# A change to a kernel

A Trainium2 kernel in raw Bass. Each change is traced through the code before it is run; then its result is given, and at the end why.

## The inputs

From the reference program:

~~~python
kernel_name = 'mk_gnn_preln_d4_gnn_r32_c1ab6c'
~~~

The reference program's inputs, by name, type and shape:

~~~text
x: float32 [3125, 128]
src: int32 [103125]
dst: int32 [103125]
edge_type_8: int32 [103125]
L0_gnn_W_root: float32 [128, 128]
L0_gnn_W_rel: float32 [128, 128]
L0_gnn_b_rel: float32 [128]
L0_gnn_gamma: float32 [128]
L0_gnn_beta: float32 [128]
L1_gnn_W_self0: float32 [128, 128]
L1_gnn_W_neigh0: float32 [128, 128]
L1_gnn_b0: float32 [128]
L1_gnn_W_self1: float32 [128, 128]
L1_gnn_W_neigh1: float32 [128, 128]
L1_gnn_b1: float32 [128]
L2_gnn_W_src: float32 [128, 128]
L2_gnn_b_src: float32 [128]
L2_gnn_W_dst: float32 [128, 128]
L2_gnn_b_dst: float32 [128]
L2_gnn_att: float32 [8, 16]
L2_gnn_bias_out: float32 [128]
L2_gnn_ln_gamma: float32 [128]
L2_gnn_ln_beta: float32 [128]
L3_gnn_w1: float32 [8, 128, 128]
L3_gnn_sl1: float32 [128, 128]
L3_gnn_b1: float32 [128]
L3_gnn_w2: float32 [8, 128, 128]
L3_gnn_sl2: float32 [128, 128]
L3_gnn_b2: float32 [128]
~~~

## The kernel

This version passes the check below. Parts that the changes do not touch are left out, as marked.

~~~python
from contextlib import ExitStack
import concourse.bass as bass
from concourse import mybir
F32 = mybir.dt.float32
I32 = mybir.dt.int32
F16 = mybir.dt.float16
B16 = mybir.dt.bfloat16
ALU = mybir.AluOpType
ACT = mybir.ActivationFunctionType
AX = mybir.AxisListType
ENG = mybir.EngineType
P = 128
N = 3125
E = 103125
NT = -(-N // P)
NP = NT * P
LAST = N - (NT - 1) * P
ET = -(-E // P)
U = 13
IT = ET // U
PARTS = ((0, 3), (3, 6), (6, 9), (9, 11), (11, U))
W = 4096 + P
PAIRS = 33
PW = PAIRS * P
PIECES = 2 * ET
PT = U
# ... lines 27 to 29 left out
HEADS = 8
HD = P // HEADS
RW = P + HEADS
# ... lines 33 to 38 left out
LASTFIRST = NP - P
# ... lines 40 to 42 left out
KT = 7
# ... lines 44 to 57 left out
assert PIECES <= PT * P and N + ET + P - 1 <= PW and ET % U == 0 and ET * P >= E and CH * 4 <= 2048
class Lane:
    def __init__(self, eng, sem):
        self.eng, self.sem, self.n = eng, sem, 0
    def after(self, *marks):
        if self.n:
            self.eng.wait_ge(self.sem, self.n)
        for sem, n in marks:
            self.eng.wait_ge(sem, n)
        return self.eng
    def need(self, *marks):
        for sem, n in marks:
            self.eng.wait_ge(sem, n)
        return self.eng
    def did(self, ins):
        ins.then_inc(self.sem, 1)
        self.n += 1
        return (self.sem, self.n)
    def now(self):
        return (self.sem, self.n)
class Dma:
    def __init__(self, sem):
        self.sem, self.n = sem, 0
    def did(self, ins):
        ins.then_inc(self.sem, 16)
        self.n += 16
        return (self.sem, self.n)
    def now(self):
        return (self.sem, self.n)
def build(nc, a, out):
    with ExitStack() as ctx:
        def sem(name):
            return ctx.enter_context(nc.semaphore(name))
        def sb(name, shape, dt=F32):
            return ctx.enter_context(nc.sbuf_tensor(name, shape, dt))
        V = Lane(nc.vector, sem("s_dve"))
        A = Lane(nc.scalar, sem("s_act"))
        T = Lane(nc.tensor, sem("s_pe"))
        G = Lane(nc.gpsimd, sem("s_pool"))
# ... lines 97 to 106 left out
        X = sb("X", [P, NT, P])
        H = sb("H", [P, NT, P])
        trio = sb("trio", [P, 3 * NP])
# ... lines 110 to 112 left out
        invdeg = trio[:, 2 * NP:3 * NP]
        pairs = trio[:, 0:PW]
        srcs = sb("srcs", [P, ET + U], I32)
        relidx = sb("relidx", [P, ET + U], I32)
        rel = sb("rel", [P, ET + U])
        d0 = sb("d0", [P, ET + U + 1], I32)
        d0row = sb("d0row", [1, IT + 1, 16], I32)
        offrow = sb("offrow", [1, IT + 1, 16], I32)
        pairrow = sb("pairrow", [1, IT + 1, 16], I32)
        pieceidx = sb("piece_column", [P, PT], I32)
        pieced = sb("piece_dst", [P, PT], I32)
        paircol = sb("pair_column", [P, PAIRS])
        below = {n: sb("tiles_" + n, [P, PAIRS]) for n in ("begun", "ended")}
        pairrel = sb("pair_node", [P, PAIRS])
        attw = sb("att_product", [P, P])
        pairoff = sb("pair_place", [1, PAIRS], I32)
        iota_i = sb("iota_i", [P, P], I32)
        iota = sb("iota", [P, P])
        ident = sb("ident", [P, P])
        ones = sb("ones", [P, P])
        zeros = sb("zeros", [P, 512], F16)
        Wt = {n: sb("w_" + n, [P, P]) for n in ("L0_rel", "L0_root", "L1_s0", "L1_n0", "L1_s1", "L1_n1",
                                                "L3_sl1", "L3_sl2")}
        wrel = sb("wrel", [P, R, P])
        bcol = {n: sb("c_" + n, [P, 1]) for n in ("L0_b_rel", "L0_gamma", "L0_beta",
                                                    "L3_b1", "L3_b2")}
        bfull = {n: sb("f_" + n, [P, P]) for n in ("L1_b0", "L1_b1", "L2_bias_out",
# ... lines 140 to 158 stand in the diff
        s_in = Dma(sem("s_in"))
        s_x = Dma(sem("s_x"))
        s_par = Dma(sem("s_par"))
        mz = V.did(V.after().memset(X[:, NT - 1, :], 0.0))
        V.did(V.after().memset(srcs[:, ET:ET + U], 0))
        V.did(V.after().memset(rel[:, ET:ET + U], 0.0))
        V.did(V.after().memset(relidx[:, ET:ET + U], 0))
        d0z = V.did(V.after().memset(d0[:, ET:ET + U + 1], 0))
        V.did(V.after().memset(zeros[:, :], 0.0))
        onz = V.did(V.after().memset(ones[:, :], 1.0))
        dense = ExitStack()
        def tmp(stack, name, shape, dt=F32):
            return stack.enter_context(nc.sbuf_tensor(name, shape, dt))
        los = tmp(dense, "edge_lo", [P, EPOCHS, STEPS_OF], F16)
        cells = tmp(dense, "edge_cell", [P, EPOCHS, STEPS_OF], F16)
        iota_lo = tmp(dense, "iota_lo", [P, P, STEPS_OF], F16)
# ... lines 175 to 181 stand in the diff
        windowrow = tmp(dense, "windowrow", [1, WINDOWS], I32)
        early = ExitStack()
        srow = tmp(early, "src_rows", [P, KT, P], I32)
        drow = tmp(early, "dst_rows", [P, KT, P], I32)
        dlast = tmp(early, "dst_last", [P, ET], I32)
        hi_i = tmp(early, "hi_i", [P, 2, KT, P], I32)
        digits = tmp(early, "digits", [P, 4, KT, P], B16)
        lower = tmp(early, "tiles_below", [P, KT * ET], B16)
        past = tmp(early, "blocks_past", [P, KT, STEPS], B16)
# ... lines 191 to 195 left out
        pid_i = tmp(early, "pid_i", [P, KT], I32)
        pid = tmp(early, "pid", [P, KT])
        first_d = tmp(early, "block_first", [P, KT])
        starts = tmp(early, "block_starts", [P, KT])
# ... lines 200 to 206 left out
        s_tabin.did(nc.sync.dma_start(dlast[:, :], a["dst_last"].to_broadcast([P, ET])))
# ... lines 208 to 211 left out
        s_x.did(nc.sync.dma_start(X[:, 0:NT - 1, :], a["x"][0:(NT - 1) * P, :].rearrange("(t p) d -> p t d", p=P)))
        s_x.did(nc.sync.dma_start(X[0:LAST, NT - 1, :], a["x"][(NT - 1) * P:N, :]))
        raw = {"L1_s0": a["L1_gnn_W_self0"], "L1_n0": a["L1_gnn_W_neigh0"],
               "L1_s1": a["L1_gnn_W_self1"], "L1_n1": a["L1_gnn_W_neigh1"]}
        wraw = {n: invdeg[:, j * P:(j + 1) * P] for j, n in enumerate(raw)}
        for n, src in raw.items():
            s_par.did(nc.sync.dma_start(wraw[n], src))
        for dst, k in ((Wt["L0_rel"], "L0_gnn_W_rel"), (Wt["L0_root"], "L0_gnn_W_root"),
                       (w_sd[:, 0:P], "L2_gnn_W_src"), (w_sd[:, RW:RW + P], "L2_gnn_W_dst"),
# ... lines 221 to 226 left out
        s_par.did(nc.sync.dma_start(bfull["L2_att"][:, :],
                                    a["L2_gnn_att"].rearrange("h (a c) -> a (h c)", a=1).to_broadcast([P, P])))
        for dst, k in ((bfull["L1_b0"], "L1_gnn_b0"), (bfull["L1_b1"], "L1_gnn_b1"),
                       (b_sd[:, 0:P], "L2_gnn_b_src"), (b_sd[:, RW:RW + P], "L2_gnn_b_dst"),
                       (bfull["L2_bias_out"], "L2_gnn_bias_out"), (bfull["L2_ln_gamma"], "L2_gnn_ln_gamma"),
                       (bfull["L2_ln_beta"], "L2_gnn_ln_beta")):
            s_par.did(nc.sync.dma_start(dst[:, :], a[k].rearrange("(a d) -> a d", a=1).to_broadcast([P, P])))
        s_in.did(nc.sync.dma_start(srcs[:, 0:ET], a["src_col"]))
        s_in.did(nc.sync.dma_start(relidx[:, 0:ET], a["type_col"]))
        s_in.did(nc.sync.dma_start(rel[:, 0:ET].bitcast(I32), a["dst_col"]))
        s_in.did(nc.sync.dma_start(d0[:, 0:ET], a["dst_first"].to_broadcast([P, ET])))
        s_in.did(nc.sync.dma_start(pieced[:, :], a["piece_col"]))
        pio = G.did(G.after().iota(pid_i[:, :], pattern=[[P, KT]], base=0, channel_multiplier=1))
# ... lines 240 to 245 left out
        paired = G.did(G.after().iota(pairrow[:, :, :], pattern=[[U, IT + 1], [1, 16]], base=0, channel_multiplier=0))
        G.did(G.after().iota(pieceidx[:, :], pattern=[[P, PT]], base=0, channel_multiplier=1))
# ... lines 248 to 251 left out
        G.did(G.after().tensor_tensor(seg[:, :, 1, 1:P], dstf[:, :, 1:P], dstf[:, :, 0:P - 1], ALU.subtract))
        G.did(G.after().tensor_scalar(seg[:, :, 0, :], seg[:, :, 1, :], 1.0, -BIG, ALU.min, ALU.mult))
        G.did(G.after().tensor_scalar(seg[:, :, 1, :], seg[:, :, 1, :], 1.0, -1.0, ALU.min, ALU.mult))
# ... lines 255 to 257 left out
        G.did(G.after().tensor_tensor(twice, twice, dstf, ALU.subtract))
        G.did(G.after().tensor_scalar(twice, twice, 1.0, 1.0, ALU.min, ALU.add))
        relled = G.did(G.after().tensor_tensor(relf, dstf[:, :, :],
                                               dstf[:, :, 0:1].to_broadcast([P, KT, P]), ALU.subtract))
# ... lines 262 to 278 left out
        V.did(V.after().scalar_tensor_tensor(out=starts[:, :], in0=starts[:, :], scalar=float(ET - 1), in1=pid[:, :],
                                             op0=ALU.min, op1=ALU.add))
# ... lines 281 to 295 left out
        V.did(V.after().scalar_tensor_tensor(out=digits[:, 0], in0=hi_i[:, 0], scalar=-float(P), in1=srow[:, :, :],
                                             op0=ALU.mult, op1=ALU.add))
# ... lines 298 to 335 left out
        V.did(V.after().scalar_tensor_tensor(out=step, in0=step, scalar=float(512 - SLOTS // 4 * CELLS), in1=jr,
                                             op0=ALU.mult, op1=ALU.add))
# ... lines 338 to 347 left out
        V.did(V.after(dsts).scalar_tensor_tensor(out=quarters(rels), in0=quarters(bs[:, :]), scalar=-float(WD),
                                                 in1=bank[:, 4:8, 0:QUARTER], op0=ALU.mult, op1=ALU.add))
        V.did(V.after().tensor_scalar(inside, rels, 0.0, None, ALU.is_ge))
        V.did(V.after().scalar_tensor_tensor(out=inside, in0=rels, scalar=float(WD), in1=inside,
                                             op0=ALU.is_lt, op1=ALU.mult))
        V.did(V.after(looked).scalar_tensor_tensor(out=quarters(rels), in0=bank[:, 0:4, 0:QUARTER], scalar=float(WD),
                                                   in1=quarters(rels), op0=ALU.mult, op1=ALU.add))
# ... lines 355 to 420 left out
        def join_moments(lo, hi):
            (me, se), (mo, so) = ((halves_of[:, lo:hi, j], halves_of[:, lo:hi, j + 1]) for j in (1, 4))
            twice_mean, diff, var = (st[n][:, lo:hi] for n in ("sum", "diff", "var"))
# ... lines 424 to 431 left out
            return V.did(V.after().scalar_tensor_tensor(out=st["shift"][:, lo:hi], in0=twice_mean, scalar=-0.5,
                                                        in1=st["rstd"][:, lo:hi], op0=ALU.mult, op1=ALU.mult))
        def relu_tiles(tiles):
            for t in tiles:
                m = A.did(nc.scalar.activation(H[:, t, :], X[:, t, :], ACT.Relu, bias=st["shift"][:, t:t + 1],
                                               scale=st["rstd"][:, t:t + 1]))
# ... lines 438 to 550 left out
        wiped = [G.did(nc.gpsimd.memset(filled[j][:, :], 0.0)) for j in (0, 1)]
        ehot_n, estep_n, ebuilt_n, eout_n = sem("s_epoch_hots"), sem("s_epoch_steps"), sem("s_epoch_built"), sem("s_epoch_out")
        s_adj = sem("s_adj_stored")
        def compare_epochs():
            V.after()
            for e in range(EPOCHS):
# ... lines 557 to 560 left out
                nc.vector.tensor_tensor(hot_cell[e % 2][:, :, :],
                                        iota_cell[:, :].unsqueeze(1).to_broadcast([P, STEPS_OF, CELLS]),
                                        cells[:, e, :].unsqueeze(2).to_broadcast([P, STEPS_OF, CELLS]),
                                        ALU.is_equal).then_inc(ehot_n, 1)
        def count_edges():
            T.need(stepped, A.now())
            for e in range(EPOCHS):
                half = sums[:, (e % 2) * 2048:(e % 2 + 1) * 2048]
# ... lines 569 to 591 left out
        def move_out():
            A.need(stepped)
            for w in range(WINDOWS):
# ... lines 595 to 597 left out
                if w < 2:
                    nc.scalar.wait_ge(*wiped[w])
                else:
                    nc.scalar.wait_ge(s_adj, 16 * (w - 1))
                for g in range(GROUP):
# ... lines 603 to 606 left out
                    nc.scalar.activation(
                        filled[w % 2][:, bass.ds(at[g], SLOTS * CELLS)].rearrange("p (a c) -> p a c", a=4),
                        bank[:, (e % 2) * 4:(e % 2) * 4 + 4, 0:SLOTS // 4 * CELLS], ACT.Copy).then_inc(eout_n, 1)
# ... lines 610 to 708 left out
                V.did(V.after(s_par.now()).tensor_tensor(attw[:, :], part[:, 0:P], bfull["L2_att"][:, :], ALU.mult))
# ... lines 710 to 752 left out
        mean, var = bn_all[:, 0:1], bn_all[:, 1:2]
# ... lines 754 to 757 left out
        V.did(V.after().tensor_tensor(bn["scale"][:, :], bn["rstd"][:, :], bcol["L0_gamma"][:, :], ALU.mult))
        V.did(V.after().scalar_tensor_tensor(out=bn["shift"][:, :], in0=mean, scalar=-1.0, in1=bn["scale"][:, :],
                                             op0=ALU.mult, op1=ALU.mult))
        m = V.did(V.after().tensor_tensor(bn["shift"][:, :], bn["shift"][:, :], bcol["L0_beta"][:, :], ALU.add))
# ... lines 762 to 764 left out
        for b, tiles in groups():
            m = A.did(nc.scalar.activation(cols_of(HT, tiles), cols_of(B1T, tiles), ACT.Relu, bias=bn["shift"][:, 0:1],
                                           scale=bn["scale"][:, 0:1]))
# ... lines 768 to 772 left out
            if tiles[-1] in (15, NT - 1):
# ... lines 774 to 776 left out
        h = relu_and_turn(16, NT, joined[1])
# ... lines 778 to 782 left out
        pair_i = B1T[:, NP - PAIRS:NP].bitcast(I32)
        G.need(h)
        G.did(G.after().iota(edge_of["begun"].bitcast(I32), pattern=[[1, ET]], base=0, channel_multiplier=0))
        numbered = G.did(G.after().iota(pair_i, pattern=[[P, PAIRS]], base=0, channel_multiplier=1))
        nc.sync.wait_ge(*h)
        s_one = Dma(sem("s_scale_ones"))
        for lo, n in ((0, P), (P, P), (2 * P, PW * HEADS // P - 2 * P)):
            s_one.did(nc.sync.dma_start(scale_t.rearrange("(a b) h -> a (b h)", b=P // HEADS)[lo:lo + n, :], ones[0:n, :]))
        s_tab.did(nc.sync.dma_start(xd_t[NP:NP + P, 0:P], ones[:, :]))
        s_tab.did(nc.sync.dma_start(xd_t[NP:NP + P, P:RW], ones[:, 0:HEADS]))
        s_last = Dma(sem("s_tile_last"))
        s_last.did(nc.sync.dma_start(edge_of["ended"].bitcast(I32), a["dst_last"].to_broadcast([P, ET])))
        T.need(h)
        drained = aggregate((6, 0, 1, 2, 3, 4, 5), 0, H, [A.now(), A.now()], keep_mean, after=while_first)
        mean = V.now()
# ... lines 798 to 808 left out
        T.need(mean)
        V.need(T.now())
        done = []
        for g in range(0, NT + 4, 4):
            tiles = list(range(g, min(g + 4, NT)))
            if tiles:
                b, m = products(tiles, "L1_n0", "L1_s0")
                last_evac[b] = m = plus_row(H, bfull["L1_b0"])(pb[b][:, 0:len(tiles) * P], tiles, m)
# ... lines 817 to 819 left out
        V.did(V.after(T.now()).tensor_tensor(X[:, :, :], X[:, :, :],
                                             bfull["L1_b1"][:, :].unsqueeze(1).to_broadcast([P, NT, P]), ALU.add))
# ... lines 822 to 835 left out
        tabled = V.now()
        A.need(T.now())
        joined = [join_moments(0, 21)]
        next_rows(summed_tiles[-1], kept[-1])
# ... lines 840 to 856 stand in the diff
        heads = tmp(attend, "tile_heads", [U, HEADS, U])
        firsts = tmp(attend, "segment_begins", [KH, P])
# ... lines 859 to 873 stand in the diff
            for t in tiles:
                b = 2 + t % 2
                T.need(*([last_row[b]] if b in last_row else []))
                m = T.did(nc.tensor.matmul(pb[b][:, 0:2 * RW], HT[:, t * P:(t + 1) * P], w_sd[:, :], start=True, stop=True))
                last_row[b] = m = plus_row(both, b_sd)(pb[b][:, 0:2 * RW], [t], m)
            if tiles[-1] in stores:
                lo, hi = stores[tiles[-1]], tiles[-1] + 1
                nc.sync.wait_ge(*m)
                for table, cols in ((xs_t, slice(0, RW)), (xd_t, slice(RW, 2 * RW))):
# ... lines 883 to 896 left out
        V.did(V.after().tensor_tensor(pairnode[:, :], paircol[:, :], below["begun"][:, :], ALU.subtract))
        m = V.did(V.after().tensor_scalar(pairnode[:, :], pairnode[:, :], 1.0, None, ALU.add))
        T.need(m, A.now())
        t = T.did(nc.tensor.matmul(pb[2][:, 0:PAIRS], ones[0:1, :], pairnode[0:1, :], start=True, stop=True))
        V.did(V.after().tensor_tensor(whole[:, :], below["begun"][:, :], below["ended"][:, :], ALU.subtract))
        V.did(V.after().tensor_scalar(whole[:, :], whole[:, :], 1.0, None, ALU.is_equal))
        V.did(V.after(t).tensor_scalar(pairrel[:, :], pb[2][:, 0:PAIRS], float(LASTFIRST), None, ALU.min))
        V.did(V.after().tensor_tensor(pairrel[:, :], pairnode[:, :], pairrel[:, :], ALU.subtract))
        V.did(V.after().scalar_tensor_tensor(out=pairrel[:, :], in0=pairrel[:, :], scalar=1.0, in1=whole[:, :],
                                             op0=ALU.add, op1=ALU.mult))
        V.did(V.after().tensor_scalar(pairrel[:, :], pairrel[:, :], 1.0, None, ALU.subtract))
        placed = places_of(pairoff[0:1, :], pairnode[0:1, :])
        nc.sync.wait_ge(*T.now())
# ... lines 910 to 920 stand in the diff
        edge_n, lt_n, bt_n, num_n = sem("s_edge_sums"), sem("s_logitsT"), sem("s_alphaT"), sem("s_weighted_sums")
        rl_n, exp_n, out_n = sem("s_positive"), sem("s_exponentials"), sem("s_sums_out")
        mul_n, lg_n, hotT_n, hot_n = sem("s_times_att"), sem("s_logits"), sem("s_hotT"), sem("s_hot")
# ... lines 924 to 930 stand in the diff
        def gather_round_rows():
            nc.gpsimd.wait_ge(*tables_stored)
            for r in range(IT):
                if r >= RING:
                    nc.gpsimd.wait_ge(msg_n, r - RING + 1)
                for c, (lo, hi) in enumerate(PARTS):
                    for k in range(lo, hi):
                        t = r * U + k
                        nc.gpsimd.indirect_dma_start(
                            rows[r % RING][:, k * RW:(k + 1) * RW], None, xs_t[:, :],
                            bass.IndirectOffsetOnAxis(ap=srcs[:, t:t + 1], axis=0)).then_inc(s_rows[r % RING][c], 16)
        def load_round(r):
# ... lines 943 to 952 stand in the diff
                nc.sync.dma_start(win[r % 2][:, k * RW:(k + 1) * RW], xd_t[bass.ds(first[k], P), :]).then_inc(s_win[r % 2], 16)
            if r > 1:
                nc.sync.wait_ge(flag_n, r - 1)
            nc.sync.dma_start(flags[:, r % 2, :], seg_tile[r * U:(r + 1) * U, :]).then_inc(s_flag[r % 2], 16)
        def store_ends(lo, hi):
            nc.sync.wait_ge(alpha_n, hi)
            for h in range(HEADS):
                s_ends.did(nc.sync.dma_start(piece_t[h, lo * U:hi * U, :].rearrange("(i k) s -> k i s", k=U),
                                             ends[h * U:(h + 1) * U, lo:hi, :]))
        def feed_rounds():
            nc.sync.wait_ge(*s_seg.now())
            nc.sync.wait_ge(*tables_stored)
            for r in range(IT):
                load_round(r)
                if r - 1 in STORED[1:-1]:
                    store_ends(STORED[STORED.index(r - 1) - 1], r - 1)
            store_ends(STORED[-2], IT)
        def add_part(r, c):
# ... lines 971 to 977 stand in the diff
            nc.tensor.wait_ge(s_rows[r % RING][c], 16 * (hi - lo) * (r // RING + 1))
            nc.tensor.matmul(pb[2 + q % 2][:, 0:(hi - lo) * RW], ident[:, :],
# ... lines 980 to 991 stand in the diff
                             start=True, stop=True).then_inc(flag_n, 1)
        def turn_logits(r):
            nc.tensor.wait_ge(lg_n, NPARTS * (r + 1))
# ... lines 995 to 1017 stand in the diff
                    sum_messages(r - 1, 3)
                    sum_messages(r - 1, 4)
            turn_alphas(IT - 1)
            for c in range(NPARTS):
                sum_messages(IT - 1, c)
        def sum_messages(r, c):
            q = NPARTS * r + c
            if c == 0:
                nc.tensor.wait_ge(hot_n, r + 1)
                nc.tensor.wait_ge(msg_n, r + 1)
            if q > 1:
                nc.tensor.wait_ge(out_n, (q - 2) // NPARTS * U + PARTS[(q - 2) % NPARTS][1])
            lo, hi = PARTS[c]
            for k in range(lo, hi):
                m = nc.tensor.matmul(pb[6 + q % 2][:, (k - lo) * P:(k - lo + 1) * P], msg[:, k * P:(k + 1) * P],
                                     hot[r % 2][:, k * P:(k + 1) * P], start=True, stop=True)
            m.then_inc(num_n, 1)
        def positive_part(r, c):
            lo, hi = PARTS[c]
            q = NPARTS * r + c
            nc.scalar.wait_ge(edge_n, q + 1)
            if r:
                nc.scalar.wait_ge(lg_n, q - NPARTS + 1)
            ev = pb[2 + q % 2][:, 0:(hi - lo) * RW].rearrange("p (k d) -> p k d", d=RW)
            nc.scalar.activation(line[:, :].rearrange("p (h k) -> p k h", k=U)[:, lo:hi, :], ev[:, :, P:RW], ACT.Copy)
            nc.scalar.activation(rl[:, c, 0:(hi - lo) * P].rearrange("p (k d) -> p k d", d=P), ev[:, :, 0:P],
                                 ACT.Relu, scale=0.8).then_inc(rl_n, 1)
        def put_sums(r, c, at):
            lo, hi = PARTS[c]
            q = NPARTS * r + c
            nc.scalar.wait_ge(num_n, q + 1)
            for k in range(lo, hi):
                if r or k:
                    nc.scalar.wait_ge(out_n, r * U + k)
                nc.scalar.activation(pairs[:, bass.ds(at[k], P)], pb[6 + q % 2][:, (k - lo) * P:(k - lo + 1) * P],
                                     ACT.Copy).then_inc(out_n, 1)
        def move_rounds():
            A.need(wiped)
            positive_part(0, 0)
            positive_part(0, 1)
            for r in range(IT + 1):
                if r:
                    at = nc.values_load_multi_w_load_instructions(
                        pairrow[0:1, r - 1, 0:U], engines=(ENG.Activation,), min_val=0, max_val=PW - P,
                        skip_runtime_bounds_check_because="made on the chip from the tiles' first nodes")[1]
                if r < IT:
                    nc.scalar.wait_ge(flag_n, r + 1)
                    nc.scalar.activation(firsts[:, :], pb[5][0:KH, 0:P], ACT.Copy).then_inc(first_n, 1)
                    for c in range(2, NPARTS):
                        positive_part(r, c)
                if r:
                    put_sums(r - 1, 0, at)
# ... lines 1070 to 1075 stand in the diff
                    positive_part(r + 1, 0)
                if r:
                    put_sums(r - 1, 2, at)
                if r + 1 < IT:
                    positive_part(r + 1, 1)
# ... lines 1081 to 1096 stand in the diff
            nc.vector.wait_ge(mul_n, q + 1)
            nc.vector.tensor_reduce(lgs[:, :].rearrange("p (h k) -> p k h", k=U)[:, lo:hi, :],
                                    lv.rearrange("p (k h c) -> p k h c", h=HEADS, c=HD), AX.X, ALU.add).then_inc(lg_n, 1)
        def messages(r):
            nc.vector.wait_ge(bt_n, r + 1)
            av = pb[4][:, P:P + KH].rearrange("p (h k) -> p k h", k=U).unsqueeze(3).to_broadcast([P, U, HEADS, HD])
            nc.vector.tensor_tensor(msg.rearrange("p (k h c) -> p k h c", h=HEADS, c=HD),
                                    rows[r % RING].rearrange("p (k d) -> p k d", d=RW)[:, :, 0:P]
                                    .rearrange("p k (h c) -> p k h c", c=HD),
                                    av, ALU.mult).then_inc(msg_n, 1)
        def softmax_of_round(r):
            done = 6 * r
            fl = pb[5][0:KH, 0:SEG]
            finishes, keeps, times = (fl[:, j * P:(j + 1) * P] for j in (1, 2, 3))
            back = slice(None, None, -1)
            logitsT = pb[4][0:KH, 0:P]
            nc.vector.wait_ge(lt_n, r + 1)
            nc.vector.wait_ge(first_n, r + 1)
            nc.vector.tensor_tensor_scan(top[:, :], firsts[:, :], logitsT, -BIG, ALU.add, ALU.max).then_inc(scan_n, 1)
            nc.vector.wait_ge(scan_n, done + 1)
            nc.vector.tensor_tensor_scan(top[:, back], finishes[:, back], top[:, back], -BIG, ALU.add,
                                         ALU.max).then_inc(scan_n, 1)
# ... lines 1119 to 1128 stand in the diff
            nc.vector.tensor_tensor_scan(den[:, :], keeps, ex[:, :], 0.0, ALU.mult, ALU.add).then_inc(scan_n, 1)
            nc.vector.wait_ge(scan_n, done + 4)
# ... lines 1131 to 1145 stand in the diff
            own = pd[:, 1:PIECES + 1]
            V.did(V.after(s_pd.now()).tensor_tensor(keeps, own, pd[:, 0:PIECES], ALU.is_equal))
            V.did(V.after().tensor_tensor(finishes, own, pd[:, 2:PIECES + 2], ALU.is_equal))
            V.did(V.after().tensor_scalar(begins, keeps, 1.0, BIG, ALU.subtract, ALU.mult))
            V.did(V.after().tensor_scalar(finishes, finishes, 1.0, BIG, ALU.subtract, ALU.mult))
            V.did(V.after().memset(single, 1.0))
            odd = [v.rearrange("h (t s) -> h t s", s=2)[:, :, 1] for v in (single, keeps)]
            V.did(V.after().tensor_tensor(odd[0], odd[0], odd[1], ALU.subtract))
            for r in range(IT + 1):
                if r < IT:
                    logits_part(r, 0)
                if r:
                    messages(r - 1)
# ... lines 1159 to 1166 stand in the diff
        weigh_rounds()
        add_edges()
        move_rounds()
        padded = trio[0:HEADS, PW:PW + PT * P]
        share = padded[:, 0:PIECES]
        local, peak = (work[0:HEADS, HOTS + PW + j * PT * P:HOTS + PW + j * PT * P + PIECES] for j in (0, 1))
        totals = work[0:HEADS, RING * U * RW:RING * U * RW + PT * P]
        weight = total = totals[:, 0:PIECES]
        piece = work[0:HEADS, RING * U * RW:RING * U * RW + 4 * ET].rearrange("h (t s) -> h t s", s=4)
        phot = work[:, HOTS:HOTS + PW].rearrange("p (j d) -> p j d", d=P)
# ... lines 1177 to 1179 left out
        nc.sync.wait_ge(edge_n, NPARTS * IT)
        s_piece = Dma(sem("s_pieces"))
        nc.sync.wait_ge(msg_n, IT)
# ... lines 1183 to 1185 left out
        V.did(V.after(pieced_in, (num_n, NPARTS * IT), (out_n, ET)).tensor_copy(halves(local), piece[:, :, 0:2]))
        A.need((out_n, ET), (msg_n, IT), (edge_n, NPARTS * IT))
        shared = A.did(A.after(pieced_in).activation(halves(share), piece[:, :, 2:4], ACT.Copy))
        T.need((out_n, ET), (hot_n, IT), (msg_n, IT), (alpha_n, IT))
        praw_in = {}
        for g in range(0, PAIRS, 4):
            js = range(g, min(g + 4, PAIRS))
# ... lines 1193 to 1198 left out
            praw_in[b] = A.did(nc.scalar.activation(praw[:, g:g + len(js), :].rearrange("p j d -> p (j d)"),
                                                    pb[b][:, 0:len(js) * P], ACT.Copy))
        turned_in = A.now()
        V.did(V.after().memset(padded[:, PIECES:PT * P], 1.0))
        V.did(V.after(shared).memset(totals[:, PIECES:PT * P], 1.0))
        V.did(V.after().tensor_tensor_scan(peak, begins, local, -BIG, ALU.add, ALU.max))
        V.did(V.after().tensor_tensor_scan(peak[:, back], finishes[:, back], peak[:, back], -BIG, ALU.add, ALU.max))
        m = V.did(V.after().tensor_tensor(local, local, peak, ALU.subtract))
        m = A.did(A.after(m).activation(local, local, ACT.Exp))
        V.did(V.after(m, shared).tensor_tensor(share, local, share, ALU.mult))
        V.did(V.after().tensor_tensor(weight, share, single, ALU.mult))
        V.did(V.after().tensor_tensor_scan(total, keeps, weight, 0.0, ALU.mult, ALU.add))
# ... lines 1211 to 1213 left out
        for j in range(PT):
            nc.tensor.transpose(pb[4][:, j * HEADS:(j + 1) * HEADS], padded[:, j * P:(j + 1) * P], ident[0:HEADS, 0:HEADS])
            t = nc.tensor.transpose(pb[5][:, j * HEADS:(j + 1) * HEADS], totals[:, j * P:(j + 1) * P],
                                    ident[0:HEADS, 0:HEADS])
        t = T.did(t)
        V.did(V.after(t).reciprocal(ppart[:, :], pb[5][:, 0:KH]))
        m = V.did(V.after().tensor_tensor(ppart[:, :], ppart[:, :], pb[4][:, 0:KH], ALU.mult))
        nc.gpsimd.wait_ge(*m)
        nc.gpsimd.wait_ge(*s_one.now())
        s_put = Dma(sem("s_scale_put"))
        for j in range(PT):
            s_put.did(nc.gpsimd.indirect_dma_start(
                scale_t[:, :], bass.IndirectOffsetOnAxis(ap=pieceidx[:, j:j + 1], axis=0),
                ppart[:, j * HEADS:(j + 1) * HEADS], None))
# ... lines 1228 to 1233 stand in the diff
        T.need(m, turned_in, placed)
        zeros_into_banks(start=True, stop=False)
        for g in range(0, PAIRS, 11):
            pv = praw[:, g:g + 11, :].rearrange("p j (h c) -> p (j h) c", c=HD)
            sv = scale[:, g:g + 11, :].rearrange("p j h -> p (j h)").unsqueeze(2).to_broadcast([P, 11 * HEADS, HD])
            m = V.did(V.need(s_scale.now(), turned_in).tensor_tensor(pv, pv, sv, ALU.mult))
# ... lines 1240 to 1243 left out
            for j in range(11):
                nc.tensor.matmul(sums[:, bass.ds(place[j], P)], praw[:, g + j, :], phot[:, g + j, :],
# ... lines 1246 to 1258 left out
        A.need(join_moments(0, NT))
        def normed_rows(tiles):
            for t in tiles:
                m = A.did(nc.scalar.activation(H[:, t, :], H[:, t, :], ACT.Identity, bias=st["shift"][:, t:t + 1],
                                               scale=st["rstd"][:, t:t + 1]))
            return m
        def gamma_and_beta(tiles, normed):
            hv = H[:, tiles[0]:tiles[-1] + 1, :]
            gamma, beta = (bfull[n][:, :].unsqueeze(1).to_broadcast([P, len(tiles), P])
                           for n in ("L2_ln_gamma", "L2_ln_beta"))
            V.did(V.need(normed).tensor_tensor(hv, hv, gamma, ALU.mult))
# ... lines 1270 to 1274 left out
        fours = [list(range(g, min(g + 4, NT))) for g in range(0, NT, 4)]
# ... lines 1276 to 1285 left out
        join_moments(0, NT)
        def scaled_rows(tiles):
            V.after()
            for t in tiles:
                m = V.did(nc.vector.tensor_scalar(H[:, t, :], X[:, t, :], st["rstd"][:, t:t + 1], st["shift"][:, t:t + 1],
                                                  ALU.mult, ALU.add))
# ... lines 1292 to 1311 left out
        attend.close()
        buffers = sb("edge_buffers", [P, 4, U, P])
        rows, hot, win, pbc = (buffers[:, j] for j in range(4))
# ... lines 1315 to 1403 left out
~~~

## The check

Each version is built for the chip and then run in the instruction-level simulator with its race detector on. The run must end, and the outputs must be finite and agree with the reference within bounds. A version can fail by a data race, a semaphore race, a deadlock, NaN or inf, wrong values, a read of memory that it has not written, or a refusal by the build. The simulator fills memory that was never written with NaN and refuses most reads of bytes that still belong to an earlier tile.

## Change 1, to the kernel above

~~~diff
--- before.py
+++ after.py
@@ -140,19 +140,19 @@
                                                    "L2_ln_gamma", "L2_ln_beta", "L2_att")}
         w_sd = sb("w_sd", [P, 2 * RW])
         b_sd = sb("b_sd", [P, 2 * RW])
-        st = {n: sb("st_" + n, [P, NT]) for n in ("sum", "mean", "var", "sd", "rstd", "diff", "shift")}
+        st = {n: sb("st_" + n, [P, NT]) for n in ("sum", "var", "sd", "rstd", "diff", "shift")}
         halves_of = sb("tile_moments", [P, NT, 6])
         bn = {n: sb("bn_" + n, [P, 1]) for n in ("sd", "rstd", "scale", "shift")}
         bn_chunks, bn_all = sb("bn_moments", [P, NCH, 6]), sb("bn_mean_var", [P, 2])
         sums = ctx.enter_context(nc.psum_tensor("sums", [P, BANKS * 512], F32))
         pb = [sums[:, i * 512:(i + 1) * 512] for i in range(BANKS)]
         bank = sums[:, :].rearrange("p (j c) -> p j c", c=512)
-        def dram(name, shape):
-            return nc.dram_tensor(name, shape, F32, kind="Internal").ap()
+        def dram(name, shape, dt=F32):
+            return nc.dram_tensor(name, shape, dt, kind="Internal").ap()
         adj = dram("adj", [P, (KT * P + SPANNED) * CELLS])
         xs_t, xd_t = dram("xs_t", [NP, RW]), dram("xd_t", [W, RW])
         rel_t = dram("rel_t", [R * NP, P])
-        rel_tile = dram("rel_tile", [KT * P, P])
+        rel_tile = dram("rel_tile", [KT * P, P], F16)
         seg_tile = dram("seg_tile", [KT * P, SEG])
         piece_t = dram("piece_t", [HEADS, ET, 4])
         scale_t = dram("scale_t", [PW, HEADS])
@@ -175,7 +175,7 @@
         iota_cell = tmp(dense, "iota_cell", [P, CELLS], F16)
         steprow = tmp(dense, "steprow", [1, EPOCHS, 32], I32)
         dstf = invdeg[:, 4 * P:(4 + KT) * P].rearrange("p (k e) -> p k e", e=P)
-        relf = invdeg[:, (4 + KT) * P:(4 + 2 * KT) * P].rearrange("p (k e) -> p k e", e=P)
+        relf = invdeg[:, (4 + KT) * P:(4 + 2 * KT) * P].bitcast(F16)[:, 0:KT * P].rearrange("p (k e) -> p k e", e=P)
         twice = invdeg[:, (4 + 2 * KT) * P:(4 + 3 * KT) * P].rearrange("p (k e) -> p k e", e=P)
         seg = HT[:, 0:KT * 3 * P].rearrange("p (k a e) -> p k a e", k=KT, a=3)
         epochrow = tmp(dense, "epochrow", [1, WINDOWS, 16], I32)
@@ -840,17 +840,21 @@
         joined.append(join_moments(21, NT))
         V.need(T.now())
         dense.close()
-        pairnode = sb("pair_first", [P, PAIRS])
-        whole = sb("pair_whole", [P, PAIRS])
         attend = ExitStack()
         HOTS = (RING + 2) * U * RW
         work = tmp(attend, "round_buffers", [P, HOTS + 5 * U * P])
         rows = [work[:, j * U * RW:(j + 1) * U * RW] for j in range(RING)]
         win = [work[:, (RING + j) * U * RW:(RING + j + 1) * U * RW] for j in (0, 1)]
-        *hot, hotT, relb, msg = (work[:, HOTS + j * U * P:HOTS + (j + 1) * U * P] for j in range(5))
+        blocks = [work[:, HOTS + j * U * P:HOTS + (j + 1) * U * P] for j in range(5)]
+        hot, hotT, msg = blocks[0:2], blocks[2:4], blocks[4]
+        relrow = tmp(attend, "rel_rows", [1, 3, U * P // 2], F16)
+        onerow = tmp(attend, "one_row", [1, P], F16)
         both = work[:, 0:NT * 2 * RW].rearrange("p (t d) -> p t d", d=2 * RW)
         KH = U * HEADS
         rl = tmp(attend, "positive", [P, len(PARTS), 3 * P])
+        pairnode, whole = (rl[:, 0, j * PAIRS:(j + 1) * PAIRS] for j in (0, 1))
+        scale = rl[:, 1, 0:PAIRS * HEADS].rearrange("p (j h) -> p j h", h=HEADS)
+        ppart = rl[:, 2, 0:PT * HEADS]
         line = tmp(attend, "linear", [P, KH])
         lgs = tmp(attend, "logits", [P, KH])
         flags = tmp(attend, "round_flags", [U, 2, SEG])
@@ -859,15 +863,12 @@
         top = tmp(attend, "segment_max", [KH, P])
         ex = tmp(attend, "exponentials", [KH, P])
         den = tmp(attend, "segment_sum", [KH, P])
-        rden = tmp(attend, "segment_inverse", [KH, P])
         alpha = tmp(attend, "alphas", [KH, P])
         ends = tmp(attend, "tile_ends", [KH, IT, 4])
         joins = [tmp(attend, f"piece_flags{j}", [HEADS, PIECES]) for j in range(2)]
         joins = [j[:, :] for j in joins]
         joins += [trio[0:HEADS, PW + j * PT * P:PW + j * PT * P + PIECES] for j in (1, 2)]
         praw = work[:, 0:PW].rearrange("p (j d) -> p j d", d=P)
-        scale = tmp(attend, "pair_scale", [P, PAIRS, HEADS])
-        ppart = tmp(attend, "piece_scale", [P, PT * HEADS])
         pd = trio[0:HEADS, PW:PW + PIECES + 2].bitcast(I32)
         def node_rows(tiles, turned):
             T.need(turned)
@@ -910,11 +911,19 @@
         nc.sync.wait_ge(*A.now())
         s_pd = Dma(sem("s_piece_dst"))
         s_pd.did(nc.sync.dma_start(pd, a["piece_dst"].to_broadcast([HEADS, PIECES + 2])))
-        A.did(A.after(T.now(), V.now()).activation(sums[:, 0:512], rel[:, 0:512], ACT.Copy))
-        A.did(nc.scalar.activation(sums[:, 512:ET], rel[:, 512:ET], ACT.Copy))
+        A.after(T.now(), V.now())
+        A.did(nc.scalar.activation(onerow[:, :], ones[0:1, :], ACT.Copy))
         A.did(nc.scalar.activation(heads[:, :, :], ident[0:U, 0:U].unsqueeze(1).to_broadcast([U, HEADS, U]), ACT.Copy))
-        reled = A.did(nc.scalar.activation(sums[:, 1024 - P:1024], bfull["L2_att"][:, :], ACT.Copy))
-        relps, attps = sums[:, 0:ET], sums[:, 1024 - P:1024]
+        A.did(nc.scalar.activation(pb[0][:, 512 - P:512], bfull["L2_att"][:, :], ACT.Copy))
+        attps = pb[0][:, 512 - P:512]
+        KEPT = (512 - P) // U
+        QUART = U * P // 4
+        spread = pb[1][:, 0:QUART]
+        rel_halves = rel_tile[0:ET, :].rearrange("t e -> (t e)").rearrange("(q w) -> q w", w=2 * QUART)
+        def rel_columns(r):
+            n = min(KEPT, IT - r) * U
+            return nc.scalar.activation(pb[0][:, 0:n], rel[:, r * U:r * U + n], ACT.Copy)
+        reled = A.did(rel_columns(0))
         tables_stored = s_tab.now()
         wiped = V.did(V.after(T.now()).memset(pairs, 0.0))
         flag_n, first_n = sem("s_flags_spread"), sem("s_begins_copied")
@@ -924,7 +933,8 @@
         scan_n, z_n, alpha_n, msg_n = sem("s_scanned"), sem("s_below_max"), sem("s_alpha"), sem("s_messages")
         s_rows = [[sem(f"s_rows{j}_{c}") for c in range(len(PARTS))] for j in range(RING)]
         s_win = [sem("s_windowsA"), sem("s_windowsB")]
-        s_relb, s_flag = sem("s_rel_rows"), [sem("s_flagsA"), sem("s_flagsB")]
+        s_relrow, s_flag = [sem(f"s_rel_row{j}") for j in range(3)], [sem("s_flagsA"), sem("s_flagsB")]
+        spread_n, relcol_n = sem("s_rel_spread"), sem("s_rel_column")
         s_ends = Dma(sem("s_ends"))
         STORED = (0, 16, 32, 48, 56, IT)
         NPARTS = len(PARTS)
@@ -943,10 +953,10 @@
             first = nc.values_load_multi_w_load_instructions(
                 d0row[0:1, r, 0:U], engines=(ENG.SP,), min_val=0, max_val=N,
                 skip_runtime_bounds_check_because="a tile's first node, padded to N at most")[1]
-            if r:
-                nc.sync.wait_ge(hotT_n, r)
-            nc.sync.dma_start(relb, rel_tile[r * U:(r + 1) * U, :].rearrange("(a t) e -> a (t e)", a=1)
-                              .to_broadcast([P, U * P])).then_inc(s_relb, 16)
+            for q in (2 * r, 2 * r + 1):
+                if q > 2:
+                    nc.sync.wait_ge(spread_n, 2 * q - 4)
+                nc.sync.dma_start(relrow[:, q % 3, :], rel_halves[q:q + 1, :]).then_inc(s_relrow[q % 3], 16)
             if r > 1:
                 nc.sync.wait_ge(edge_n, NPARTS * (r - 1))
             for k in range(U):
@@ -971,7 +981,7 @@
             lo, hi = PARTS[c]
             q = NPARTS * r + c
             if c == 0:
-                nc.tensor.wait_ge(hotT_n, r + 1)
+                nc.tensor.wait_ge(hotT_n, 4 * r + 4)
                 nc.tensor.wait_ge(s_win[r % 2], 16 * U * (r // 2 + 1))
             if q > 1:
                 nc.tensor.wait_ge(rl_n, q - 1)
@@ -980,12 +990,20 @@
                              rows[r % RING][:, lo * RW:hi * RW], start=True, stop=False)
             for k in range(lo, hi):
                 m = nc.tensor.matmul(pb[2 + q % 2][:, (k - lo) * RW:(k - lo + 1) * RW],
-                                     hotT[:, k * P:(k + 1) * P], win[r % 2][:, k * RW:(k + 1) * RW],
+                                     hotT[r % 2][:, k * P:(k + 1) * P], win[r % 2][:, k * RW:(k + 1) * RW],
                                      start=False, stop=(k == hi - 1))
             m.then_inc(edge_n, 1)
         def turn_alphas(r):
             nc.tensor.wait_ge(alpha_n, r + 1)
             nc.tensor.transpose(pb[4][:, P:P + KH], alpha[:, :], ident[0:KH, 0:KH]).then_inc(bt_n, 1)
+        def spread_rels(r, j):
+            q = 2 * r + j // 2
+            if j % 2 == 0:
+                nc.tensor.wait_ge(s_relrow[q % 3], 16 * (q // 3 + 1))
+            if r or j:
+                nc.tensor.wait_ge(hotT_n, 4 * r + j)
+            nc.tensor.matmul(spread, onerow[:, :], relrow[:, q % 3, j % 2 * QUART:(j % 2 + 1) * QUART],
+                             start=True, stop=True).then_inc(spread_n, 1)
         def spread_flags(r):
             nc.tensor.wait_ge(s_flag[r % 2], 16 * (r // 2 + 1))
             nc.tensor.matmul(pb[5][0:KH, 0:SEG], heads[:, :, :].rearrange("k h j -> k (h j)"), flags[:, r % 2, :],
@@ -995,23 +1013,34 @@
             nc.tensor.matmul(pb[4][0:KH, 0:P], line[:, :], ident[:, :], start=True, stop=False)
             nc.tensor.matmul(pb[4][0:KH, 0:P], lgs[:, :], ident[:, :], start=False, stop=True).then_inc(lt_n, 1)
         def add_edges():
-            T.need(reled, V.now())
+            T.need(reled, wiped)
+            for r in (0, 1):
+                for j in range(4):
+                    spread_rels(r, j)
             add_part(0, 0)
             add_part(0, 1)
             for r in range(IT):
                 if r:
                     turn_alphas(r - 1)
                 spread_flags(r)
+                if r + 2 < IT:
+                    spread_rels(r + 2, 0)
                 for c in range(2, NPARTS):
                     add_part(r, c)
                 turn_logits(r)
+                if r + 2 < IT:
+                    spread_rels(r + 2, 1)
                 if r:
                     sum_messages(r - 1, 0)
                     sum_messages(r - 1, 1)
+                if r + 2 < IT:
+                    spread_rels(r + 2, 2)
                 if r + 1 < IT:
                     add_part(r + 1, 0)
                 if r:
                     sum_messages(r - 1, 2)
+                if r + 2 < IT:
+                    spread_rels(r + 2, 3)
                 if r + 1 < IT:
                     add_part(r + 1, 1)
                 if r:
@@ -1070,6 +1099,9 @@
                 if r < IT:
                     nc.scalar.wait_ge(z_n, r + 1)
                     nc.scalar.activation(ex[:, :], ex[:, :], ACT.Exp).then_inc(exp_n, 1)
+                    if (r + 1) % KEPT == 0:
+                        nc.scalar.wait_ge(hot_n, r + 1)
+                        rel_columns(r + 1).then_inc(relcol_n, 1)
                 if r:
                     put_sums(r - 1, 1, at)
                 if r + 1 < IT:
@@ -1081,16 +1113,19 @@
                 if r:
                     put_sums(r - 1, 3, at)
                     put_sums(r - 1, 4, at)
-        def turned_hots(r):
-            nc.vector.wait_ge(s_relb, 16 * (r + 1))
-            if r:
-                nc.vector.wait_ge(edge_n, NPARTS * r)
-            nc.vector.tensor_scalar(hotT, relb, paircol[:, 0:1], None, ALU.is_equal).then_inc(hotT_n, 1)
+        def turned_hots(r, j):
+            nc.vector.wait_ge(spread_n, 4 * r + j + 1)
+            if r > 1 and j == 0:
+                nc.vector.wait_ge(edge_n, NPARTS * (r - 1))
+            nc.vector.tensor_scalar(hotT[r % 2][:, j * QUART:(j + 1) * QUART], spread, paircol[:, 0:1], None,
+                                    ALU.is_equal).then_inc(hotT_n, 1)
         def logits_part(r, c):
             lo, hi = PARTS[c]
             q = NPARTS * r + c
             w = (hi - lo) * P
             nc.vector.wait_ge(rl_n, q + 1)
+            if r and r % KEPT == 0 and c == 0:
+                nc.vector.wait_ge(relcol_n, r // KEPT)
             lv = rl[:, c, 0:w]
             nc.vector.tensor_tensor(lv.rearrange("p (k d) -> p k d", d=P), lv.rearrange("p (k d) -> p k d", d=P),
                                     attps.unsqueeze(1).to_broadcast([P, hi - lo, P]), ALU.mult).then_inc(mul_n, 1)
@@ -1119,10 +1154,14 @@
             nc.vector.wait_ge(scan_n, done + 2)
             nc.vector.tensor_tensor(ex[:, :], logitsT, top[:, :], ALU.subtract).then_inc(z_n, 1)
             nc.vector.tensor_copy(ends[:, r, 0:2], top[:, 0:P:P - 1])
+            if r + 2 < IT:
+                turned_hots(r + 2, 1)
             nc.vector.tensor_tensor(hot[r % 2].rearrange("p (k d) -> p k d", d=P),
                                     iota[:, :].unsqueeze(1).to_broadcast([P, U, P]),
-                                    relps[:, r * U:(r + 1) * U].unsqueeze(2).to_broadcast([P, U, P]),
+                                    pb[0][:, r % KEPT * U:(r % KEPT + 1) * U].unsqueeze(2).to_broadcast([P, U, P]),
                                     ALU.is_equal).then_inc(hot_n, 1)
+            if r + 2 < IT:
+                turned_hots(r + 2, 2)
             nc.vector.wait_ge(exp_n, r + 1)
             nc.vector.tensor_tensor(ex[:, :], ex[:, :], times, ALU.mult).then_inc(scan_n, 1)
             nc.vector.wait_ge(scan_n, done + 3)
@@ -1131,15 +1170,17 @@
             nc.vector.tensor_tensor_scan(den[:, back], finishes[:, back], den[:, back], -BIG, ALU.add,
                                          ALU.max).then_inc(scan_n, 1)
             nc.vector.wait_ge(scan_n, done + 5)
-            nc.vector.reciprocal(rden[:, :], den[:, :]).then_inc(scan_n, 1)
+            nc.vector.reciprocal(alpha[:, :], den[:, :]).then_inc(scan_n, 1)
             nc.vector.tensor_copy(ends[:, r, 2:4], den[:, 0:P:P - 1])
             nc.vector.wait_ge(scan_n, done + 6)
-            nc.vector.tensor_tensor(alpha[:, :], ex[:, :], rden[:, :], ALU.mult).then_inc(alpha_n, 1)
+            nc.vector.tensor_tensor(alpha[:, :], ex[:, :], alpha[:, :], ALU.mult).then_inc(alpha_n, 1)
+            if r + 2 < IT:
+                turned_hots(r + 2, 3)
         def weigh_rounds():
             nc.vector.wait_ge(*reled)
-            turned_hots(0)
-            V.did(V.after().tensor_scalar(d0[:, 0:ET], d0[:, 0:ET], float(LASTFIRST), 0.0, ALU.subtract, ALU.max))
-            V.did(V.after().tensor_tensor(rel[:, 0:ET], rel[:, 0:ET], d0[:, 0:ET], ALU.add))
+            for r in (0, 1):
+                for j in range(4):
+                    turned_hots(r, j)
             V.did(V.after().tensor_tensor(H[:, :, :], H[:, :, :],
                                           bfull["L2_bias_out"][:, :].unsqueeze(1).to_broadcast([P, NT, P]), ALU.add))
             begins, finishes, keeps, single = joins
@@ -1159,8 +1200,8 @@
                 if r < IT:
                     for c in range(1, NPARTS):
                         logits_part(r, c)
-                    if r + 1 < IT:
-                        turned_hots(r + 1)
+                    if r + 2 < IT:
+                        turned_hots(r + 2, 0)
                     softmax_of_round(r)
         gather_round_rows()
         feed_rounds()
@@ -1228,6 +1269,8 @@
         nc.sync.wait_ge(*s_put.now())
         s_scale = Dma(sem("s_scale_in"))
         s_scale.did(nc.sync.dma_start(scale[:, :, :], scale_t.rearrange("(j p) h -> p j h", p=P)))
+        V.did(V.after((relcol_n, (IT - 1) // KEPT)).tensor_scalar(d0[:, 0:ET], d0[:, 0:ET], float(LASTFIRST), 0.0, ALU.subtract, ALU.max))
+        V.did(V.after().tensor_tensor(rel[:, 0:ET], rel[:, 0:ET], d0[:, 0:ET], ALU.add))
         V.after((num_n, NPARTS * IT), (edge_n, NPARTS * IT))
         for j in range(PAIRS):
             nc.vector.tensor_scalar(phot[:, j, :], iota[:, :], pairrel[:, j:j + 1], None, ALU.is_equal)
~~~

### Trace

1. Hunks in order.
- Setup: `st["mean"]` goes; `rel_tile` becomes F16; `relf` becomes an F16 view of the same `invdeg` columns.
- Buffers: `relb` becomes a second `hotT`; new `relrow` [1,3,832] and `onerow` [1,128], both F16. `pairnode`, `whole`, `scale`, `ppart` become views of `rl`; `rden` goes.
- PSUM: bank 0 holds 29 rounds of `rel` columns plus `attps`; bank 1 holds `spread`.
- Semaphores: `s_relrow` x3, `spread_n`, `relcol_n` replace `s_relb`.
- `load_round` loads half rows; PE gains `spread_rels`; `add_edges` needs `wiped` instead of `V.now()`.
- ACT gains `rel_columns` refills; `turned_hots` runs in quarters two rounds ahead; `alpha` takes the reciprocal in place; the `d0`/`rel` shift moves after the rounds.

2. Sizes. E=103125 gives ET=806, IT=62, PIECES=1612. KEPT=384//13=29, so columns 0:377 and `attps` at 384:512 do not meet. QUART=416, which fits a 512-column bank. `rel_halves` is 806*128=103168 elements over 832, so 124 rows, exactly 2*62. Relative nodes within a tile of 128 edges are small integers, exact in F16. The last refill is min(29, 62-58)*13=52 columns, `rel[:, 754:806]`. These shapes close.

3. Operands. The spread matmul has F16 stationary [1,128] and F16 moving [1,416], fp32 output in bank 1. `onerow` is written by ACT before `reled`, on which PE waits. `turned_hots` has one PSUM tensor, the hot compare one PSUM tensor, so the limit of one PSUM input per VectorE instruction that the Trainium skill's PSUM page gives is kept. `relf` is written by GpSimd in SBUF. The store into `rel_tile` is in left-out lines; both ends are now F16.

4. `relrow` slots. Question: can a load overwrite an unread half? For q>2 SP does `wait_ge(spread_n, 2 * q - 4)`. q=3: value 2, both quarters of q=0 done. q=60: value 116=2*57+2, half 57 done in the same slot 0. PE waits `16 * (q // 3 + 1)`; q=60 gives 336, its 21st load. The next load of a slot is issued only after PE consumed the previous one, so two loads never share a count in flight.

5. Bank 1. PE before quarter (r,j) waits `hotT_n` 4r+j, all earlier quarters read. DVE waits `spread_n` 4r+j+1. Write and read alternate strictly. Quarter (0,0) has no wait of this kind, but `T.need(reled, wiped)` covers earlier ACT and DVE users.

6. `hotT` reuse. `turned_hots(r,0)` for r>1 waits `edge_n` 5(r-1). For r=2 that is 5: parts (0,0) to (0,4), all readers of `hotT[0]`. Quarters 1 to 3 follow on DVE. `add_part(r,0)` waits `hotT_n` 4r+4, the fourth quarter of r. Closed on both sides.

7. Deadlock, prologue. PE runs (0,0)..(1,3), DVE the same eight, SP halves 0 to 3. Half 3 waits `spread_n` 2, already coming. The `V.did` of the joins now stand after the quarters; the old `T.need(..., V.now())`, with `add_edges` called after `weigh_rounds`, would have waited for those. `wiped` precedes the quarters, so there is no ring. The lost wait covered joins and the H bias, which PE does not touch in the rounds.

8. Deadlock, middle round r=28. PE: `turn_alphas(27)` needs alpha_n 28; flags; spread(30,0) needs hotT_n 120, i.e. quarter (29,3), which DVE issues after alpha(27). That quarter needs spread(29,3), in PE's round 27 before its closing sums. Half 60 needs spread_n 116, and SP past `load_round(29)`, which waits edge_n 140 and flag_n 28; both were produced by PE's round 27.
   PE then runs parts 2 to 4, `turn_logits(28)`, spread(30,1) after quarter (30,0). DVE does quarter (30,0) after its logits, waiting edge_n 145, which `add_part(28,4)` gives. Quarter (30,1) follows z and precedes hot(28). Quarter (30,2) needs spread(30,2), after sums (27,0),(27,1); those wait on ACT outputs of its loop 27. Quarter (30,3) needs spread after sum (27,2), which needs `put_sums(27,0)`, placed on ACT before its z wait. No cycle.

9. A `store_ends` on SP could delay half loads: at loop index 17 it waits alpha_n 16, and the following `load_round(18)` serves PE round 16. PE there has already waited alpha_n 16 in `turn_alphas(15)`. Closed. In rounds 60 and 61 the guards `r + 2 < IT` drop all four spreads and all four quarters alike.

10. Bank 0 refill. At r=28 ACT does exp, then `wait_ge(hot_n, r + 1)`=29, then writes bank 0. Question: does DVE read bank 0 meanwhile? After hot(28), DVE touches bank 1, bank 5 and SBUF until `logits_part(29,0)`, which waits relcol_n 29//29=1 before `attps`. At r=57 the count becomes 2, met by `logits_part(58,0)`. hot(28) depends on exp nowhere, and spread(30,1) comes straight after `turn_logits`, so ACT's new wait cannot ring.

11. `rel` shift. Refills need unshifted `rel`; the shift waits `(relcol_n, (IT - 1) // KEPT)`=2, both refills. Printed readers between the old and new place use only the unshifted columns. Some lines there are left out.

12. `alpha`. The reciprocal overwrites `alpha` while PE may read round r-1? `messages(r-1)` waited bt_n r before `softmax_of_round(r)`. The product reads after `scan_n` done+6 and writes the same elements.

13. Views of `rl`. `pairnode` and `whole` are finished before `wiped` if `places_of` runs on VectorE; its body is left out. ACT's first writes follow `A.need(wiped)`. `ppart` and `scale` are written after every `rl` read: lg_n feeds PE, lt_n returns to DVE, then `m`, `s_put`, SP. The 66, 264 and 104 columns fit in 384.

14. Tail views. `local` and `peak` now overlap `hotT[1]` where `relb` was. Its PE reads end with edge_n 310, passed through rl_n to DVE before the tail.

15. Space. `relrow` and `onerow` add 5248 bytes; `rden`, `scale`, `ppart`, the two pair tiles and `st["mean"]` return about 2350. The total cannot be formed, since RING and R are left out. A use of `st["mean"]` in left-out lines cannot be seen.

16. Weighing: no fault follows from the printed lines. The riskiest new access is ACT's refill of bank 0 beside DVE's reads, closed by `nc.scalar.wait_ge(hot_n, r + 1)` and `nc.vector.wait_ge(relcol_n, r // KEPT)`. What remains is the engine of `places_of` and the space total. The forecast is a pass.

Verdict before the run: it passes the check (chance of passing: 79 in 100).

### Result

The version passed the check. It also gave the right result on a Trainium2 chip.

## Why change 1 passed

A near version deadlocked:

~~~text
DeadlockException: Deadlock detected!
simulate(): machine quiescent with 22 timeline(s) still parked — deadlock:
  core 0 I-18321: parked on SemWait { wait: SyncWait { sync_type: semaphore, id: 164, ant_name: Some("s_messages"), wait_mode: sem_ge_imm, wait_value: Some(1), wait_reg: None }, receive_overhead_ns: 8 }
  core 0 I-20805: parked on SemWait { wait: SyncWait { sync_type: semaphore, id: 187, ant_name: Some("s_rel_spread"), wait_mode: sem_ge_imm, wait_value: Some(1), wait_reg: None }, receive_overhead_ns: 0 }
[cut]
~~~

From that version to this one (the hunks that bear on the fault; 10 others are left out):

~~~diff
--- before.py
+++ after.py
@@ -1011,8 +1014,8 @@
             nc.tensor.matmul(pb[4][0:KH, 0:P], lgs[:, :], ident[:, :], start=False, stop=True).then_inc(lt_n, 1)
         def add_edges():
-            T.need(reled, V.now())
+            T.need(reled, wiped)
             for r in (0, 1):
-                spread_rels(r, 0)
-                spread_rels(r, 1)
+                for j in range(4):
+                    spread_rels(r, j)
             add_part(0, 0)
             add_part(0, 1)
@@ -1107,10 +1114,10 @@
                     put_sums(r - 1, 3, at)
                     put_sums(r - 1, 4, at)
-        def turned_hots(r, half):
-            nc.vector.wait_ge(spread_n, 2 * r + half + 1)
-            if r > 1 and half == 0:
+        def turned_hots(r, j):
+            nc.vector.wait_ge(spread_n, 4 * r + j + 1)
+            if r > 1 and j == 0:
                 nc.vector.wait_ge(edge_n, NPARTS * (r - 1))
-            nc.vector.tensor_scalar(hotT[r % 2][:, half * HALF:(half + 1) * HALF].rearrange("p (b e) -> p b e", b=2), spread,
-                                    paircol[:, 0:1], None, ALU.is_equal).then_inc(hotT_n, 1)
+            nc.vector.tensor_scalar(hotT[r % 2][:, j * QUART:(j + 1) * QUART], spread, paircol[:, 0:1], None,
+                                    ALU.is_equal).then_inc(hotT_n, 1)
         def logits_part(r, c):
             lo, hi = PARTS[c]
@@ -1165,9 +1175,11 @@
             nc.vector.wait_ge(scan_n, done + 6)
             nc.vector.tensor_tensor(alpha[:, :], ex[:, :], alpha[:, :], ALU.mult).then_inc(alpha_n, 1)
+            if r + 2 < IT:
+                turned_hots(r + 2, 3)
         def weigh_rounds():
             nc.vector.wait_ge(*reled)
             for r in (0, 1):
-                turned_hots(r, 0)
-                turned_hots(r, 1)
+                for j in range(4):
+                    turned_hots(r, j)
             V.did(V.after().tensor_tensor(H[:, :, :], H[:, :, :],
                                           bfull["L2_bias_out"][:, :].unsqueeze(1).to_broadcast([P, NT, P]), ALU.add))
~~~

It could most easily have broken at the start of the rounds. Here `turned_hots` takes its input from PE: DVE waits on `spread_n`, which only `spread_rels` raises. `weigh_rounds()` is called before `add_edges()`, so a `V.now()` taken in `add_edges` counts the H bias and the joins. DVE does these after the `turned_hots` of rounds 0 and 1.

The near version kept `T.need(reled, V.now())`. PE therefore waited for those later VectorE marks, while VectorE stood at its first `spread_n` wait. Nothing could raise it.

The message shows `s_rel_spread` parked at 1. In that version `turned_hots(0, 0)` waits for 1 (`2 * r + half + 1`), so I-20805 is likely that wait; the near version's loads on SP are not printed, so a wait for 1 there cannot be excluded. The `s_messages` wait at 1 is likely the gather at r = RING, a consequence. PE's own park is not in the printed part.

`T.need(reled, wiped)` breaks the ring, because `wiped` is issued before `weigh_rounds`. The original kernel could keep `V.now()`: its `turned_hots(0)` waited on `s_relb`, a DMA that needed no PE work in round 0.

The deciding rule comes from the code: a mark taken at `now()` includes everything counted so far while the program is written. The near version changed other lines too, and none was run alone.

The trace in hindsight. Step 7 decided it: it set the eight prologue quarters against the joins and named the old `V.now()` wait as the one that closes a ring, which is the near version's fault. The recounts agree: 124 half rows, half 60 at `spread_n` 116, `hotT_n` 120, `edge_n` 140 and 145, refills after rounds 28 and 57, 5248 bytes added.

Step 2's small relative nodes, step 3's store into `rel_tile`, step 11's other readers, step 13's `places_of` and step 15's space and `st["mean"]` rested on left-out lines or a guess. The pass settles these for the check, and the right result on a chip supports the values.

To carry over. When a buffer that a DMA filled is instead produced through another engine, recheck each start-up wait taken with `now()`: if it counts work queued behind the consumer of the new product, the producer must wait on an earlier mark instead, as here on `wiped`, or that work must be issued before the consumer.
